# A change to a kernel

A Trainium2 kernel in raw Bass. Each change is traced through the code before it is run; then its result is given, and at the end why.

## The inputs

From the reference program:

~~~python
kernel_name = 'mk_lm_tower_d1_tok_ids2048_r4_417db0'
~~~

The reference program's inputs, by name, type and shape:

~~~text
x: int32 [32, 128]
L0_tok_weight: float32 [32000, 512]
L0_tok_lora_A: float32 [16, 32000]
L0_tok_lora_B: float32 [512, 16]
L0_tok_magnitude: float32 [512]
L0_attn_w_q: float32 [512, 512]
L0_attn_w_k: float32 [512, 512]
L0_attn_w_v: float32 [512, 512]
L0_attn_w_o: float32 [512, 512]
L0_ffn_Wr: float32 [8, 512]
L0_ffn_Wg: float32 [8, 352, 512]
L0_ffn_Wu: float32 [8, 352, 512]
L0_ffn_Wd: float32 [8, 512, 352]
L0_ffn_Wsg: float32 [704, 512]
L0_ffn_Wsu: float32 [704, 512]
L0_ffn_Wsd: float32 [512, 704]
~~~

## The kernel

This version passes the check below. Parts that the changes do not touch are left out, as marked.

~~~python
from contextlib import ExitStack
import concourse.bass as bass
from concourse import mybir
F32 = mybir.dt.float32
F32R = mybir.dt.float32r
BF16 = mybir.dt.bfloat16
I32 = mybir.dt.int32
U32 = mybir.dt.uint32
ALU = mybir.AluOpType
ACT = mybir.ActivationFunctionType
X_AXIS = mybir.AxisListType.X
P = 128
SEQS, T = 32, 128
D = 512
KT = D // P
HEADS, DH = 16, 32
# ... lines 17 to 20 left out
EXPERTS, TOP = 8, 2
# ... lines 22 to 27 left out
HALF = CHUNK // 2
SEQ_GROUP = 4
assert CHUNKS == SEQS
def after(eng, semaphore, value):
    if not isinstance(value, int) or value > 0:
        eng.wait_ge(semaphore, value)
# ... lines 34 to 41 left out
def embed(nc, ids, table, table_c, lora_a, lora_a_t, lora_b_t, magnitude_t, attn_ws, H, rows_i, h_in, wT, w_scale, S_bc, ident, ones):
    with ExitStack() as ctx:
# ... lines 44 to 47 left out
        def sem(name):
            return ctx.enter_context(nc.semaphore(name))
# ... lines 50 to 63 left out
        part = sb("part", [P, 2, KT])
        total = sb("total", [P, KT])
        root = sb("root", [P, KT])
        half = sb("half", [P, KT])
# ... lines 68 to 92 left out
        def _(sp):
# ... lines 94 to 121 left out
        def _(pool):
# ... lines 123 to 130 left out
            def gather(i):
                after(pool, gathered[i % SEQ_GROUP], 16 * (i // SEQ_GROUP))
                at = bass.IndirectOffsetOnAxis(ap=rows_i[:, i:i + 1], axis=0)
# ... lines 134 to 154 left out
        def _(act):
# ... lines 156 to 199 left out
        def _(dve):
# ... lines 201 to 246 left out
            def trip(g):
                first = isinstance(g, int) and g == 0
# ... lines 249 to 282 left out
        def _(pe):
# ... lines 284 to 286 left out
            def lora_half(g, half):
# ... lines 288 to 290 left out
                at = slice(half * D // 2, (half + 1) * D // 2)
                for j in range(SEQ_GROUP):
                    mm = pe.matmul(lora_ps[j][:, at], a_group_t[DH * j:DH * (j + 1), :], b_rep[DH * j:DH * (j + 1), at], start=True, stop=True)
                if half:
                    mm.then_inc(lora_done, 1)
            def products(c, g, q):
                pe.wait_ge(a_lo, 4 + c + 1)
                for k in range(KT):
                    pe.wait_ge(added, c * KT + k + 1)
                    for h in range(2):
                        mm = pe.matmul(norm_ps[k % 2][:, h, 0:HALF], b_split[:, k * P:(k + 1) * P],
# ... lines 302 to 326 left out
            for k in range(KT):
                pe.wait_ge(diagonal, k + 1)
                mm = pe.matmul(misc_ps[:, k * P:(k + 1) * P], ones[:, :], diag[:, k, :], start=(k == 0), stop=(k == KT - 1),
# ... lines 330 to 337 left out
def attend(nc, table, packed, w_stage, router_t, x2_dram, x2T_dram, H, rows_i, h_in, wT, w_scale, S_bc, ident, ones, gate_values, gate_experts):
    with ExitStack() as ctx:
# ... lines 340 to 345 left out
        def sem(name):
            return ctx.enter_context(nc.semaphore(name))
# ... lines 348 to 365 left out
        QT = pair("QT", [P, KT, T])
        K_T = pair("K_T", [P, KT, T])
# ... lines 368 to 391 left out
        S = ps("S", [P, GROUPS, 512])
        bank = [ps(f"bank{i}", [P, 512]) for i in range(4)]
# ... lines 394 to 413 left out
        PROBS_BANK = (1, 0, 1, 2)
# ... lines 415 to 425 left out
        def _(sp):
            sp.dma_start(wr[:, :, :], router_t.rearrange("(k p) e -> p k e", p=P)).then_inc(w_in, 16)
            sp.dma_start(w_stage[:, :], packed[EXPERTS]).then_inc(stage_in, 16)
            def body(ahead, norm, fit, proj, score, out, route):
                if route.yes:
                    sp.wait_ge(x2_done, route.next)
                    sp.dma_start(x2_dram[bass.ds(route.i * T, T), :], x2[route.b][:, :]).then_inc(x2_out[route.b], 16)
                    sp.wait_ge(x2T_done, route.next)
                    sp.dma_start(x2T_dram[bass.ds(route.i, 1), :, :].rearrange("s p d -> (s p) d"),
                                 x2T[route.b][:, :, :].rearrange("p k t -> p (k t)")).then_inc(x2T_out[route.b], 16)
# ... lines 436 to 441 left out
        def _(pool):
# ... lines 443 to 447 left out
            def body(ahead, norm, fit, proj, score, out, route):
                if fit.yes:
                    pool.wait_ge(dequant_done, fit.next)
                    after(pool, spread_done, fit.i - 1)
                    pool.tensor_tensor(diag[fit.b][:, :], ident[:, :], dequant[fit.b][:, 0:1].to_broadcast([P, P]), ALU.mult).then_inc(diag_done, 1)
                    pool.wait_ge(diag_done, fit.next)
                if norm.yes:
                    pool.wait_ge(moments_done, norm.next)
                    after(pool, y_done, norm.i)
                    pool.tensor_tensor(rstd[norm.b][:, 0:1], moments[norm.b][:, 1:2], eps[:, :], ALU.add).then_inc(eps_added, 1)
                    pool.wait_ge(eps_added, norm.next)
                    pool.tensor_tensor(rstd[norm.b][:, 1:2], rstd[norm.b][:, 0:1], minus_half[:, :], ALU.pow).then_inc(rstd_done, 1)
                    pool.wait_ge(rstd_done, norm.next)
                if out.yes:
                    pool.wait_ge(moments2_done, out.next)
                    pool.tensor_tensor(rstd2[:, 0:1], moments2[:, 1:2], eps[:, :], ALU.add).then_inc(eps2_added, 1)
                    pool.wait_ge(eps2_added, out.next)
                    after(pool, x2_done, out.i)
                    pool.tensor_tensor(rstd2[:, 1:2], rstd2[:, 0:1], minus_half[:, :], ALU.pow).then_inc(rstd2_done, 1)
                    pool.wait_ge(rstd2_done, out.next)
                if ahead.yes:
                    if out.yes:
                        pool.wait_ge(x2_done, out.next)
                    pool.wait_ge(h_in[ahead.i % EARLY_ROWS], 16 * (ahead.i // EARLY_ROWS + 1))
                    pool.tensor_tensor(row(H, ahead.i), row(H, ahead.i), S_bc[:, :], ALU.mult).then_inc(rows_scaled, 1)
                    pool.wait_ge(rows_scaled, ahead.next)
                    if EARLY_ROWS <= ahead.i + ROWS_AHEAD < SEQS:
                        add_table_row(pool, table, rows_i, h_in, H, ahead.i + ROWS_AHEAD)
# ... lines 476 to 478 left out
        def _(act):
            def body(ahead, norm, fit, proj, score, out, route):
# ... lines 481 to 529 left out
                if fit.yes:
# ... lines 531 to 535 left out
                    act.activation(scale_bc[:, :], bank[3][:, 0:T], ACT.Copy).then_inc(scale_bc_done, 1)
            steps(act, body)
        @block.vector
        def _(dve):
            dve.tensor_scalar(qk_scale[:, :], w_scale[:, 0:1], w_scale[:, 1:2], DH**-0.5, ALU.mult, ALU.mult).then_inc(dve_const, 1)
# ... lines 541 to 547 left out
            def body(ahead, norm, fit, proj, score, out, route):
# ... lines 549 to 552 left out
                if out.yes:
# ... lines 554 to 556 left out
                    dve.tensor_scalar(dequant2[:, :], absmax2[:, :], QUANT_MIN, 1.0 / QMAX, ALU.max, ALU.mult).then_inc(dequant2_done, 1)
# ... lines 558 to 560 left out
                    dve.tensor_scalar(o_scale[:, :], dequant2[:, :], w_scale[:, 3:4], None, ALU.mult).then_inc(o_scaled, 1)
                bc = scale_bc[:, :].unsqueeze(1).to_broadcast([P, KT, T])
                if proj.yes:
                    dve.wait_ge(scale_bc_done, proj.next)
                    dve.wait_ge(q_done, proj.next)
                    dve.scalar_tensor_tensor(out=QT[proj.b][:, :, :], in0=bank[0][:, :].rearrange("p (k t) -> p k t", k=KT), scalar=qk_scale[:, 0:1],
                                             in1=bc, op0=ALU.mult, op1=ALU.mult).then_inc(QT_done, 1)
# ... lines 568 to 570 left out
                if norm.yes:
                    carry(rows_scaled, norm.next)
                    dve.bn_stats(stats[:, :], row(H, norm.i)).then_inc(stats_done, 1)
                if proj.yes:
                    dve.wait_ge(k_done, proj.next)
                    dve.tensor_tensor(K_T[proj.b][:, :, :], bank[2][:, :].rearrange("p (k t) -> p k t", k=KT), bc, ALU.mult).then_inc(K_scaled, 1)
                if route.yes:
                    dve.wait_ge(logits_done, route.next)
                    dve.tensor_reduce(neg_logit[:, :], bank[3][:, 0:EXPERTS], X_AXIS, ALU.max, negate=True).then_inc(neg_logit_done, 1)
# ... lines 580 to 585 left out
                if out.yes:
# ... lines 587 to 589 left out
                    dve.scalar_tensor_tensor(out=row(H, out.i), in0=bank[2][:, :], scalar=o_scale[:, 0:1], in1=row(H, out.i),
                                             op0=ALU.mult, op1=ALU.add).then_inc(residual_done, 1)
                    carry(residual_done, out.next)
                    dve.bn_stats(stats2[:, :], row(H, out.i)).then_inc(stats2_done, 1)
                if norm.yes:
                    dve.wait_ge(rstd_done, norm.next)
                    after(dve, z_done, norm.i - 1)
                    dve.tensor_scalar(y[norm.b][:, :], row(H, norm.i), moments[norm.b][:, 0:1], rstd[norm.b][:, 1:2], ALU.subtract, ALU.mult).then_inc(y_done, 1)
# ... lines 598 to 600 left out
                if norm.yes:
# ... lines 602 to 605 left out
                    dve.tensor_scalar(dequant[norm.b][:, :], absmax[:, :], QUANT_MIN, 1.0 / QMAX, ALU.max, ALU.mult).then_inc(dequant_done, 1)
                    dve.wait_ge(dequant_done, norm.next)
                    dve.reciprocal(quant[norm.b][:, :], dequant[norm.b][:, :]).then_inc(quant_done, 1)
                if fit.yes:
                    dve.wait_ge(dequant_done, fit.next)
                    after(dve, V_done, fit.i - 1)
                    dve.tensor_scalar(v_scale[fit.b][:, :], dequant[fit.b][:, :], w_scale[:, 2:3], None, ALU.mult).then_inc(v_scaled, 1)
                if route.yes:
# ... lines 614 to 616 left out
                    dve.tensor_scalar(gate[:, :], e_logit[:, :], e_inv[:, 0:1], None, ALU.mult).then_inc(gate_done, 1)
# ... lines 618 to 621 left out
                    dve.tensor_scalar(row(gate_values, route.i), top_v[:, 0:TOP], 1.0, None, ALU.mult).then_inc(gates_kept, 1)
                    dve.wait_ge(top_i_done, route.next)
                    dve.tensor_scalar(row(gate_experts, route.i), top_i[:, 0:TOP], 1.0, None, ALU.mult).then_inc(gates_kept, 1)
                if out.yes:
                    dve.wait_ge(rstd2_done, out.next)
                    after(dve, x2_out[out.b], (out.i // 2) * 16 if isinstance(out.i, int) else (out.i - out.b) * 8)
                    dve.tensor_scalar(x2[out.b][:, :], row(H, out.i), moments2[:, 0:1], rstd2[:, 1:2], ALU.subtract, ALU.mult).then_inc(x2_done, 1)
                if score.yes:
# ... lines 630 to 635 left out
                    dve.tensor_tensor(heads, summed[:, :, :, 0:DH], inv_sum[:, :, :].unsqueeze(3).to_broadcast([P, GROUPS, PER_GROUP, DH]),
                                      ALU.mult).then_inc(attn_done, 1)
# ... lines 638 to 640 left out
        def _(pe):
            pe.wait_ge(const_made, 4)
            pe.wait_ge(w_in, 16)
            def turn(to, tile, identity):
                for k in range(KT):
                    mm = pe.transpose(to[:, k * T:(k + 1) * T], tile[:, k * P:(k + 1) * P], identity[:, :])
                return mm
            def body(ahead, norm, fit, proj, score, out, route):
                def turn_probs(j):
                    pe.wait_ge(exp_done, score.i * GROUPS + j + 1)
                    for m in range(PER_GROUP):
                        mm = pe.transpose(bank[PROBS_BANK[j]][:, m * T:(m + 1) * T], prob[:, j, m * T:(m + 1) * T], ident[:, :])
                    mm.then_inc(prob_turned, 1)
                def heads(j):
                    pe.wait_ge(probT_done, score.i * GROUPS + j + 1)
                    for m in range(PER_GROUP):
                        mm = pe.matmul(S[:, j, m * (DH + 1):(m + 1) * (DH + 1)], probT[:, j, m * T:(m + 1) * T],
                                       VX[score.b][:, j * PER_GROUP + m, :], start=True, stop=True)
                    mm.then_inc(heads_done, 1)
                def project(which, to, done):
                    for m in range(KT):
                        for k in range(KT):
                            mm = pe.matmul(bank[to][:, m * T:(m + 1) * T], wT[which][:, k, m * P:(m + 1) * P], xqT[proj.b][:, k, :],
                                           start=(k == 0), stop=(k == KT - 1))
                    mm.then_inc(done, 1)
# ... lines 666 to 668 left out
                if score.yes:
# ... lines 670 to 672 left out
                    for m in range(KT):
                        for j in range(GROUPS):
                            at = slice(DH * j, DH * (j + 1))
                            mm = pe.matmul(S[:, j, m * T:(m + 1) * T], QT[score.b][at, m, :], K_T[score.b][at, m, :], start=True, stop=True)
                            if m == KT - 1:
                                mm.then_inc(scores_done, 1)
                if route.yes:
                    pe.wait_ge(x2_done, route.next)
                    turn(bank[1], x2[route.b], ident).then_inc(x2_turned, 1)
                if out.yes:
# ... lines 683 to 685 left out
                    turn(bank[0], z2, ident).then_inc(aq_turned, 1)
                if proj.yes:
                    project(1, 2, k_done)
                if route.yes:
# ... lines 690 to 693 left out
                    for k in range(KT):
                        mm = pe.matmul(bank[3][:, 0:EXPERTS], x2T[route.b][:, k, :], wr[:, k, :], start=(k == 0), stop=(k == KT - 1))
                    mm.then_inc(logits_done, 1)
                if score.yes:
                    turn_probs(0)
                if out.yes:
# ... lines 700 to 702 left out
                    for k in range(KT):
                        mm = pe.matmul(bank[2][:, :], aqT[:, k, :], wT[3][:, k, :], start=(k == 0), stop=(k == KT - 1))
                    mm.then_inc(projected, 1)
# ... lines 706 to 713 left out
                if fit.yes:
                    pe.wait_ge(z_done, fit.next)
                    turn(bank[0], z[fit.b], ident).then_inc(xq_turned, 1)
# ... lines 717 to 732 left out
                if fit.yes:
                    pe.wait_ge(xqT_done, fit.next)
                    pe.wait_ge(scale_bc_done, fit.next)
                    for k in range(KT):
                        mm = pe.matmul(bank[3][:, :], xqT[fit.b][:, k, :], wT[2][:, k, :], start=(k == 0), stop=(k == KT - 1))
                    mm.then_inc(v_done, 1)
            steps(pe, body)
ROUTED_F = 352
F_TILES = ((0, 128), (128, 128), (256, 96))
WIDE, NARROW = 64, 32
UP_ORDER = ((0, 128), (128, 128), (256, WIDE), (256 + WIDE, NARROW))
UP_COLS = KT * 2 * ROUTED_F
DOWN_COLS = len(F_TILES) * D
PACKED = UP_COLS + DOWN_COLS
LO_STEPS = (2, 2, 1)
PIECES = ((0, UP_COLS // 2), (UP_COLS // 2, UP_COLS), (UP_COLS, PACKED))
BLOCK = 2 * P
TOKENS = SEQS * T
SHARED_BLOCKS = TOKENS // BLOCK
FULL_BLOCKS = TOP * TOKENS // BLOCK
HALF_BLOCKS = EXPERTS - 1
ROUTED_BLOCKS = FULL_BLOCKS + HALF_BLOCKS
SLOT_TILES = 2 * FULL_BLOCKS + HALF_BLOCKS
def experts(nc, packed, w_stage, x2_dram, x2T_dram, slot_token, y_dram, out, H, ident, ones, gate_values, gate_experts):
    with ExitStack() as ctx:
# ... lines 758 to 761 left out
        def sem(name):
            return ctx.enter_context(nc.semaphore(name))
        w_split = [sb(f"w_split{i}", [P, 2 * PACKED], F32R) for i in range(2)]
        K_COLS, BOTH_FROM, BOTH_TO = 4 * ROUTED_F, 2 * ROUTED_F - 2 * NARROW, 2 * ROUTED_F + 2 * NARROW
        up_all = [w[:, 0:2 * UP_COLS].rearrange("p (k c) -> p k c", k=KT) for w in w_split]
        up_hi = [u[:, :, 0:2 * ROUTED_F] for u in up_all]
        up_narrow = [u[:, :, BOTH_FROM:BOTH_TO] for u in up_all]
        up_lo = [u[:, :, BOTH_TO:K_COLS] for u in up_all]
# ... lines 770 to 777 left out
        xT_hi = [sb(f"xT_hi{i}", [P, KT, BLOCK], F32R) for i in range(2)]
        xT_lo = [sb(f"xT_lo{i}", [P, KT, BLOCK], F32R) for i in range(2)]
        act_g = sb("act_g", [P, 3, BLOCK])
        h = sb("h", [P, 3, BLOCK])
        h_hi = [sb(f"h_hi{i}", [P, 3, BLOCK], F32R) for i in range(2)]
        h_lo = [sb(f"h_lo{i}", [P, 3, BLOCK], F32R) for i in range(2)]
# ... lines 784 to 789 left out
        block_expert = sb("block_expert", [P, ROUTED_BLOCKS], I32)
# ... lines 791 to 794 left out
        E, SE = EXPERTS, EXPERTS * SEQS
# ... lines 796 to 798 left out
        before = early(comb[1], 0, E, SEQS)
# ... lines 800 to 802 left out
        block_no = early(y, 0, ROUTED_BLOCKS, E)
        slot_f = early(y, 512, 1, TOP * SEQS)
        tile_f = early(y, 576, 1, TOP * SEQS)
        block_f = early(y, 640, 1, ROUTED_BLOCKS)
        count = early(y, 700, 1, E)
        count_i = early(y, 708, 1, E, I32)
        past_odd = early(y, 320, HALF_BLOCKS, E)
        odd_no = early(y, 384, 1, HALF_BLOCKS)
# ... lines 811 to 814 left out
        nothing = early(y, 896, 1, SLOT_TILES, I32)
        below = sb("below", [P, P])
        xT_ps = ps("xT_ps", [P, KT, BLOCK])
        up_ps = [ps(f"up_ps{j}", [P, 512]) for j in range(3)]
        down_ps = [ps(f"down_ps{j}", [P, 512]) for j in range(2)]
        route_ps = ps("route_ps", [P, 512])
        made, masked, plan, counted, blocks_known = sem("made"), sem("masked"), sem("plan"), sem("counted"), sem("blocks_known")
        table_zeroed, scattered, table_in = sem("table_zeroed"), sem("scattered"), sem("table_in")
        stage_in = [sem(f"stage_in{i}") for i in range(3)]
        w_hi_done = [sem(f"w_hi_done{i}") for i in range(3)]
        w_lo_done = [sem(f"w_lo_done{i}") for i in range(3)]
        rows_in = [sem(f"rows_in{i}") for i in range(2)]
# ... lines 827 to 843 stand in the diff
            return 1 if kind == "H" else 2
        def split(tile, kind):
            return tile[:, :, 0:tiles(kind) * P].rearrange("p k (r t) -> p k r t", r=tiles(kind))
        def turned(odd, kind):
            return split(xT_ps, kind) if kind in ("B", "H") else xr[odd][:, :, :].rearrange("p r (k t) -> p k r t", k=KT)
        def w_buffer(odd, kind):
            return (odd + 1) % 2 if kind in ("B", "H") else 0
        def each_block(eng, body, after_first=None, after_second=None, after_fourth=None):
            body(0, 0, "A", None, "A")
            if after_first:
                after_first()
            body(1, 1, "A", "A", "A")
            if after_second:
                after_second()
            body(2, 0, "A", "A", "A")
            body(3, 1, "A", "A", "A")
            if after_fourth:
                after_fourth()
            with eng.Fori(0, (B_FROM - 6) // 2) as m:
                for u in range(2):
# ... lines 864 to 881 stand in the diff
            body(N - 1, 0, "C", "C", None)
        @block.sync
        def _(sp):
            def load_weights(w, expert):
                for piece, (a, b) in enumerate(PIECES):
                    after(sp, w_lo_done[piece], w * LO_STEPS[piece])
                    sp.dma_start(w_stage[:, a:b], packed[bass.ds(expert, 1), :, a:b].rearrange("e p c -> (e p) c")).then_inc(stage_in[piece], 16)
            def load_rows(n, odd, first):
# ... lines 890 to 902 stand in the diff
            sp.dma_start(slot_token.rearrange("(p c) x -> p (c x)", p=P), nothing[:, 0, :]).then_inc(table_zeroed, 16)
            load_rows(2, 0, 0)
            load_rows(3, 1, 0)
            sp.wait_ge(blocks_known, 1)
            block_weights(0)
            with sp.Fori(0, (SHARED_BLOCKS - 4) // 2) as m:
                for u in range(2):
# ... lines 910 to 919 stand in the diff
            load_weights(LAST_W, EXPERTS + 1)
            store_rows(ROUTED_BLOCKS - 3)
            load_rows(C_FROM + 1, 1 - C_FROM % 2, C_FROM)
            store_rows(ROUTED_BLOCKS - 2)
            store_rows(ROUTED_BLOCKS - 1)
            with sp.Fori(0, (SHARED_BLOCKS - 2) // 2) as m:
                for u in range(2):
                    load_rows(m * 2 + (C_FROM + 2 + u), u % 2 ^ (C_FROM % 2), C_FROM)
            def store_out(i):
                sp.wait_ge(combined, (i + 1) * TOP)
                sp.dma_start(out[bass.ds(i, 1), :, :].rearrange("s p d -> (s p) d"), row(H, i)).then_inc(out_stored, 16)
            with sp.Fori(0, SEQS) as i:
                store_out(i)
            sp.wait_ge(out_stored, 16 * SEQS)
            sp.wait_ge(y_stored, 16 * ROUTED_BLOCKS)
        @block.gpsimd
        def _(pool):
            pool.iota(expert_no, pattern=[[1, E], [0, SEQS]], base=0, channel_multiplier=0, allow_small_or_imprecise_dtypes=True).then_inc(made, 1)
            pool.iota(block_no[:, 0:FULL_BLOCKS, :], pattern=[[2, FULL_BLOCKS], [0, E]], base=0, channel_multiplier=0,
                      allow_small_or_imprecise_dtypes=True).then_inc(made, 1)
            pool.iota(block_no[:, FULL_BLOCKS:, :], pattern=[[1, HALF_BLOCKS], [0, E]], base=2 * FULL_BLOCKS, channel_multiplier=0,
# ... lines 941 to 949 left out
            pool.wait_ge(plan, 1)
            for t in range(TOP):
                for i in range(SEQS):
                    pool.indirect_dma_start(out=slot_token, out_offset=bass.IndirectOffsetOnAxis(ap=table_i[:, t * SEQS + i:t * SEQS + i + 1], axis=0),
                                            in_=token_i[:, i:i + 1], in_offset=None).then_inc(scattered, 16)
            pool.wait_ge(scattered, 16 * TOP * SEQS)
            pool.dma_start(slot_tokens[:, :], slot_token.rearrange("(p c) x -> p (c x)", p=P)).then_inc(table_in, 16)
            pool.wait_ge(table_in, 16)
            for r in range(ROUTED_BLOCKS):
                n = B_FROM + r
                if r < 2:
# ... lines 961 to 968 stand in the diff
            for i in range(SEQS):
                after(pool, combined, (i - 1) * TOP)
                for t in range(TOP):
                    pool.indirect_dma_start(out=comb[i % 2][:, t, :], out_offset=None, in_=y_dram,
                                            in_offset=bass.IndirectOffsetOnAxis(ap=slot_i[:, t * SEQS + i:t * SEQS + i + 1], axis=0)).then_inc(comb_in[i % 2], 16)
        @block.scalar
        def _(act):
            def turned_hi(n, odd, kind):
                if kind in ("B", "H"):
                    act.wait_ge(x_turned, n - B_FROM + 1)
                elif kind == "A":
                    act.wait_ge(rows_in[odd], (n - odd) * 8 + 16)
                else:
                    act.wait_ge(rows_in[odd], (n - C_FROM - (1 - odd)) * 8 + 16 + B_FROM * 8)
                after(act, up_done, (n - 1) * 3)
                act.activation(split(xT_hi[odd], kind), turned(odd, kind), ACT.Copy).then_inc(xT_hi_done, 1)
            def weights_hi(w, piece, buffer):
                after(act, stage_in[piece], w * 16)
                act.activation(hi_part(piece, buffer), staged(piece), ACT.Copy).then_inc(w_hi_done[piece], 1)
            def take_y(n, kind):
                if kind == "B":
# ... lines 990 to 1018 stand in the diff
                    weights_hi(w, 2, buffer)
            weights_hi(0, 0, 0)
            weights_hi(0, 1, 0)
            turned_hi(0, 0, "A")
            weights_hi(0, 2, 0)
            each_block(act, body)
        @block.vector
        def _(dve):
            def turned_lo(n, odd, kind):
                dve.wait_ge(xT_hi_done, n + 1)
                after(dve, up_done, (n - 1) * 3)
                dve.tensor_tensor(split(xT_lo[odd], kind), turned(odd, kind), split(xT_hi[odd], kind).bitcast(F32), ALU.subtract).then_inc(xT_lo_done, 1)
            def weights_lo(w, piece, buffer):
                dve.wait_ge(w_hi_done[piece], w + 1)
                whole, hi = staged(piece), hi_part(piece, buffer).bitcast(F32)
                if piece == 2:
                    dve.tensor_tensor(down_lo[buffer], whole, hi, ALU.subtract).then_inc(w_lo_done[piece], 1)
                else:
                    k = slice(2 * piece, 2 * piece + 2)
                    dve.tensor_tensor(up_lo[buffer][:, k, :], whole[:, :, 0:BOTH_FROM], hi[:, :, 0:BOTH_FROM], ALU.subtract).then_inc(w_lo_done[piece], 1)
                    dve.tensor_tensor(up_narrow[buffer][:, k, 2 * NARROW:4 * NARROW], whole[:, :, BOTH_FROM:2 * ROUTED_F],
                                      hi[:, :, BOTH_FROM:2 * ROUTED_F], ALU.subtract).then_inc(w_lo_done[piece], 1)
# ... lines 1041 to 1066 left out
            def plan_experts():
# ... lines 1068 to 1080 left out
                dve.tensor_copy(block_expert[:, :], block_f[:, 0, :]).then_inc(blocks_known, 1)
            def plan_slots():
# ... lines 1083 to 1101 left out
                for t in range(TOP):
                    did(dve.tensor_tensor(hot[t], hot[t], upto, ALU.mult))
                    did(dve.tensor_reduce(slot_f[:, 0, t * SEQS:(t + 1) * SEQS], hot[t].rearrange("p e s -> p s e"), X_AXIS, ALU.add))
# ... lines 1105 to 1107 left out
                did(dve.tensor_scalar(tile_f[:, 0, :], tile_f[:, 0, :], float(1 - P * SLOT_TILES), None, ALU.mult))
                did(dve.scalar_tensor_tensor(out=tile_f[:, 0, :], in0=slot_f[:, 0, :], scalar=float(SLOT_TILES), in1=tile_f[:, 0, :],
                                             op0=ALU.mult, op1=ALU.add))
                dve.tensor_copy(table_i[:, :], tile_f[:, 0, :]).then_inc(plan, 1)
            def take_y(n, kind):
                if kind in ("B", "H"):
                    dve.wait_ge(down_done, n * 2 + 1)
                    after(dve, y_stored, (n - B_FROM) * 16)
                    dve.tensor_copy(y[:, 0, :], down_ps[0][:, :]).then_inc(y_taken, 3 - tiles(kind))
                elif kind:
                    first = 0 if kind == "A" else C_FROM
                    for r in range(2):
                        i = (n - first) * 2 + r
                        dve.wait_ge(down_done, n * 2 + r + 1)
                        dve.tensor_tensor(row(H, i), row(H, i), down_ps[r][:, :], ALU.add).then_inc(y_taken, 1)
            def combine(i, odd):
                dve.wait_ge(comb_in[odd], (i - odd) * TOP * 8 + TOP * 16)
                for t in range(TOP):
                    if t:
# ... lines 1127 to 1159 stand in the diff
                if kind == "C" and kind_before == "C":
                    dve.wait_ge(y_taken, n * 2)
                    if not isinstance(n, int) or n > C_FROM + 1:
                        for r in range(2):
                            combine((n - (C_FROM + 1)) * 2 + r, r)
            weights_lo(0, 0, 0)
            weights_lo(0, 1, 0)
            turned_lo(0, 0, "A")
            weights_lo(0, 2, 0)
            plan_choices()
            each_block(dve, body, plan_blocks, plan_experts, plan_slots)
            take_y(N - 1, "C")
            dve.wait_ge(y_taken, 2 * N)
            for i in range(SEQS - 2, SEQS):
                combine(i, i % 2)
        @block.tensor
        def _(pe):
            def count_choices():
                pe.wait_ge(masked, 2)
                pe.wait_ge(counted, 3)
                flat = chosen.rearrange("p e s -> p (e s)")
                pe.matmul(route_ps[:, 0:SE], below[:, :], flat, start=True, stop=True)
                pe.matmul(route_ps[:, SE:2 * SE], ones[:, :], flat, start=True, stop=True).then_inc(masked, 1)
            def three(out, a_hi, a_lo, b_hi, b_lo, first, last):
# ... lines 1184 to 1216 stand in the diff
                for r in range(tiles(kind)):
                    after(pe, y_taken, n * 2)
                    for j, (_, f) in enumerate(F_TILES):
                        c = j * D
                        mm = three(down_ps[r][:, :], h_hi[odd][0:f, j, r * P:(r + 1) * P], h_lo[odd][0:f, j, r * P:(r + 1) * P],
                                   down_hi[buffer][0:f, c:c + D], down_lo[buffer][0:f, c:c + D], j == 0, j == 2)
                    mm.then_inc(down_done, 3 - tiles(kind))
# ... lines 1224 to 1237 stand in the diff
                        mm = pe.transpose(xT_ps[:, k, r * P:(r + 1) * P], xr[odd][:, r, k * P:(k + 1) * P], ident[:, :])
                mm.then_inc(x_turned, 1)
            each_block(pe, body, count_choices)
            down(N - 1, 0, "C", LAST_W, 0)
def tower(nc, a, out):
    x2_dram = nc.dram_tensor("x2_rows", [TOKENS, D], F32, kind="Internal").ap()
    x2T_dram = nc.dram_tensor("x2_turned", [SEQS, P, D], F32, kind="Internal").ap()
    y_dram = nc.dram_tensor("slot_rows", [SLOT_TILES * P, D], F32, kind="Internal").ap()
    slot_token = nc.dram_tensor("slot_token", [SLOT_TILES * P, 1], I32, kind="Internal").ap()
    with ExitStack() as ctx:
        def sb(name, shape, dt=F32):
            return ctx.enter_context(nc.sbuf_tensor(name, shape, dt))
        H = sb("H", [P, SEQS, D])
        ident, ones = sb("ident", [P, P]), sb("ones", [P, P])
        gate_values, gate_experts = sb("gate_values", [P, SEQS, TOP]), sb("gate_experts", [P, SEQS, TOP])
        w_stage = sb("w_stage", [P, PACKED])
        with ExitStack() as attention:
            wT = [attention.enter_context(nc.sbuf_tensor(f"wT_{n}", [P, KT, D], BF16)) for n in "qkvo"]
            w_scale = attention.enter_context(nc.sbuf_tensor("w_scale", [P, 4], F32))
            S_bc = attention.enter_context(nc.sbuf_tensor("S_bc", [P, D], F32))
            rows_i = attention.enter_context(nc.sbuf_tensor("rows_i", [P, SEQS], I32))
# ... lines 1259 to 1263 left out
def kernel(x, L0_tok_weight, L0_tok_lora_A, L0_tok_lora_B, L0_tok_magnitude, L0_attn_w_q, L0_attn_w_k, L0_attn_w_v, L0_attn_w_o,
# ... lines 1265 to 1279 left out
    both = packed[:, :, :UP_COLS].reshape(n, P, KT, 2 * ROUTED_F)
    for start, f in UP_ORDER:
        for half, w in enumerate((gates, ups)):
            at = 2 * start + half * f
# ... lines 1284 to 1305 left out
~~~

## The check

Each version is built for the chip and then run in the instruction-level simulator with its race detector on. The run must end, and the outputs must be finite and agree with the reference within bounds. A version can fail by a data race, a semaphore race, a deadlock, NaN or inf, wrong values, a read of memory that it has not written, or a refusal by the build. The simulator fills memory that was never written with NaN and refuses most reads of bytes that still belong to an earlier tile.

## Change 1, to the kernel above

~~~diff
--- before.py
+++ after.py
@@ -827,17 +827,30 @@
         rows_gathered = [sem(f"rows_gathered{i}") for i in range(2)]
         x_turned, xT_hi_done, xT_lo_done = sem("x_turned"), sem("xT_hi_done"), sem("xT_lo_done")
         up_done, silu_done, h_done, h_hi_done, h_lo_done = sem("up_done"), sem("silu_done"), sem("h_done"), sem("h_hi_done"), sem("h_lo_done")
-        tail_added = sem("tail_added")
+        tail_added, h_turned = sem("tail_added"), sem("h_turned")
+        both_half = up_ps[0][:, :].rearrange("p (a g f) -> p a g f", a=2, g=2)
+        gate_half, up_half = both_half[:, :, 0, :], both_half[:, :, 1, :]
+        tail_half = 2 * WIDE + 2 * NARROW
+        def turns_before(n):
+            return ROUTED[:n - B_FROM].count("H")
         down_done, y_taken, y_stored = sem("down_done"), sem("y_taken"), sem("y_stored")
         comb_in = [sem(f"comb_in{i}") for i in range(2)]
         combined, out_stored = sem("combined"), sem("out_stored")
         block = ctx.enter_context(nc.Block())
         B_FROM = SHARED_BLOCKS
-        H_FROM = B_FROM + FULL_BLOCKS
         C_FROM = B_FROM + ROUTED_BLOCKS
         N = C_FROM + SHARED_BLOCKS
         LAST_W = ROUTED_BLOCKS + 1
-        assert (C_FROM - B_FROM) % 2 == 1 and B_FROM % 2 == 0 and FULL_BLOCKS % 2 == 0
+        ROUTED = ("BBBBH" * HALF_BLOCKS + "B" * (FULL_BLOCKS - 4 * HALF_BLOCKS))
+        assert len(ROUTED) == ROUTED_BLOCKS and ROUTED.count("B") == FULL_BLOCKS
+        def plan_no(r):
+            return ROUTED[:r].count("B") if ROUTED[r] == "B" else FULL_BLOCKS + ROUTED[:r].count("H")
+        def first_tile(r):
+            no = plan_no(r)
+            return 2 * no if ROUTED[r] == "B" else FULL_BLOCKS + no
+        def kind_of(n):
+            return "A" if n < B_FROM else ROUTED[n - B_FROM] if n < C_FROM else "C"
+        assert (C_FROM - B_FROM) % 2 == 1 and B_FROM % 2 == 0
         def w_of(n, kind):
             return 0 if kind == "A" else LAST_W if kind == "C" else n - (B_FROM - 1)
         def tiles(kind):
@@ -864,18 +877,8 @@
                     body(m * 2 + (4 + u), u, "A", "A", "A")
             body(B_FROM - 2, 0, "A", "A", "A")
             body(B_FROM - 1, 1, "A", "A", "B")
-            body(B_FROM, 0, "B", "A", "B")
-            body(B_FROM + 1, 1, "B", "B", "B")
-            with eng.Fori(0, (FULL_BLOCKS - 4) // 2) as m:
-                for u in range(2):
-                    body(m * 2 + (B_FROM + 2 + u), u, "B", "B", "B")
-            body(H_FROM - 2, 0, "B", "B", "B")
-            body(H_FROM - 1, 1, "B", "B", "H")
-            body(H_FROM, 0, "H", "B", "H")
-            for n in range(H_FROM + 1, C_FROM - 1):
-                body(n, n % 2, "H", "H", "H")
-            body(C_FROM - 1, 0, "H", "H", "C")
-            body(C_FROM, 1, "C", "H", "C")
+            for n in range(B_FROM, C_FROM + 1):
+                body(n, n % 2, kind_of(n), kind_of(n - 1), kind_of(n + 1))
             with eng.Fori(0, (SHARED_BLOCKS - 2) // 2) as m:
                 for u in range(2):
                     body(m * 2 + (C_FROM + 1 + u), u % 2, "C", "C", "C")
@@ -890,13 +893,11 @@
                 after(sp, xT_lo_done, n - 1)
                 sp.dma_start(xr[odd][:, :, :], x2T_dram[bass.ds((n - first) * 2, 2), :, :].rearrange("s p d -> p s d")).then_inc(rows_in[odd], 16)
             def block_weights(r):
-                load_weights(r + 1, sp.value_load(block_expert[0:1, bass.ds(r, 1)], min_val=0, max_val=EXPERTS - 1))
+                load_weights(r + 1, sp.value_load(block_expert[0:1, bass.ds(plan_no(r), 1)], min_val=0, max_val=EXPERTS - 1))
             def store_rows(r):
                 sp.wait_ge(y_taken, (r + B_FROM + 1) * 2)
-                if isinstance(r, int) and r >= FULL_BLOCKS:
-                    sp.dma_start(y_dram[bass.ds((r + FULL_BLOCKS) * P, P), :], y[:, 0, :]).then_inc(y_stored, 16)
-                else:
-                    sp.dma_start(y_dram[bass.ds(r * BLOCK, BLOCK), :].rearrange("(a p) d -> p a d", p=P), y[:, :, :]).then_inc(y_stored, 16)
+                count = tiles(ROUTED[r])
+                sp.dma_start(y_dram[bass.ds(first_tile(r) * P, count * P), :].rearrange("(a p) d -> p a d", p=P), y[:, 0:count, :]).then_inc(y_stored, 16)
             load_rows(0, 0, 0)
             load_rows(1, 1, 0)
             sp.wait_ge(made, 6)
@@ -910,10 +911,7 @@
                     load_rows(m * 2 + (4 + u), u, 0)
             for r in range(1, 3):
                 block_weights(r)
-            with sp.Fori(0, FULL_BLOCKS) as r:
-                block_weights(r + 3)
-                store_rows(r)
-            for r in range(FULL_BLOCKS, ROUTED_BLOCKS - 3):
+            for r in range(ROUTED_BLOCKS - 3):
                 block_weights(r + 3)
                 store_rows(r)
             load_rows(C_FROM, C_FROM % 2, C_FROM)
@@ -961,8 +959,8 @@
                     pool.wait_ge(xT_lo_done, n - 1)
                 else:
                     pool.wait_ge(x_turned, r - 1)
-                for a in range(2 if r < FULL_BLOCKS else 1):
-                    tile = 2 * min(r, FULL_BLOCKS) + max(r - FULL_BLOCKS, 0) + a
+                for a in range(tiles(ROUTED[r])):
+                    tile = first_tile(r) + a
                     pool.indirect_dma_start(out=xr[n % 2][:, a, :], out_offset=None, in_=x2_dram,
                                             in_offset=bass.IndirectOffsetOnAxis(ap=slot_tokens[:, tile:tile + 1], axis=0)).then_inc(rows_gathered[n % 2], 16)
             pool.wait_ge(y_stored, 16 * ROUTED_BLOCKS)
@@ -990,29 +988,47 @@
                     act.wait_ge(down_done, n * 2 + 2)
                     after(act, y_stored, (n - B_FROM) * 16)
                     act.activation(y[:, 1, :], down_ps[1][:, :], ACT.Copy).then_inc(y_taken, 1)
+            def silu_full(n, odd):
+                for j, (_, f) in enumerate(F_TILES):
+                    act.wait_ge(up_done, n * 3 + j + 1)
+                    after(act, h_done, (n - 1) * 4 + j + 1 + j // 2)
+                    wide = WIDE if j == 2 else f
+                    act.activation(act_g[0:wide, j, :], up_ps[j][0:wide, 0:BLOCK], ACT.Silu).then_inc(silu_done, 1)
+                    if j == 2:
+                        act.activation(act_g[WIDE:P, j, :], up_ps[j][WIDE:P, BLOCK:2 * BLOCK], ACT.Copy).then_inc(silu_done, 1)
+                        act.wait_ge(tail_added, n * 2 + 1)
+                        act.activation(act_g[WIDE:f, j, :], act_g[WIDE:f, j, :], ACT.Silu).then_inc(silu_done, 1)
+                    act.wait_ge(h_done, n * 4 + j + 1 + j // 2)
+                    after(act, down_done, (n - 1) * 2)
+                    act.activation(h_hi[odd][0:f, j, :], h[0:f, j, :], ACT.Copy).then_inc(h_hi_done, 1)
+            def silu_half(n):
+                act.wait_ge(up_done, n * 3 + 1)
+                after(act, h_done, n * 4)
+                act.activation(act_g[:, 0, :].rearrange("p (a f) -> p a f", a=2), gate_half, ACT.Silu).then_inc(silu_done, 1)
+                act.wait_ge(up_done, n * 3 + 3)
+                act.activation(act_g[:, 1, 0:WIDE], up_ps[1][:, 0:WIDE], ACT.Silu).then_inc(silu_done, 1)
+                act.activation(act_g[:, 1, WIDE:WIDE + NARROW], up_ps[1][:, 2 * WIDE:2 * WIDE + NARROW], ACT.Silu).then_inc(silu_done, 3)
+            def turned_h_hi(n, odd):
+                act.wait_ge(h_turned, turns_before(n) + 1)
+                after(act, down_done, (n - 1) * 2)
+                act.activation(h_hi[odd][:, 0:2, 0:P], up_ps[2][:, 0:2 * P].rearrange("p (j t) -> p j t", j=2), ACT.Copy).then_inc(h_hi_done, 2)
+                act.activation(h_hi[odd][0:96, 2, 0:P], up_ps[2][0:96, 2 * P:3 * P], ACT.Copy).then_inc(h_hi_done, 1)
             def body(n, odd, kind, kind_before, kind_after):
                 if kind_after:
                     turned_hi(n + 1, 1 - odd, kind_after)
-                new = kind_after in ("B", "H") or (kind, kind_after) == ("H", "C")
+                if kind_before == "H":
+                    turned_h_hi(n - 1, 1 - odd)
+                new = kind_after in ("B", "H") or (kind, kind_after) == ("B", "C")
                 w = w_of(n + 1, kind_after) if new else None
                 buffer = w_buffer(1 - odd, kind_after) if new else None
                 if new:
                     act.wait_ge(up_done, n * 3)
                     weights_hi(w, 0, buffer)
                     weights_hi(w, 1, buffer)
-                cols = tiles(kind) * P
-                for j, (_, f) in enumerate(F_TILES):
-                    act.wait_ge(up_done, n * 3 + j + 1)
-                    after(act, h_done, (n - 1) * 4 + j + 1 + j // 2)
-                    wide = WIDE if j == 2 else f
-                    act.activation(act_g[0:wide, j, 0:cols], up_ps[j][0:wide, 0:cols], ACT.Silu).then_inc(silu_done, 1)
-                    if j == 2:
-                        act.activation(act_g[WIDE:P, j, 0:cols], up_ps[j][WIDE:P, BLOCK:BLOCK + cols], ACT.Copy).then_inc(silu_done, 1)
-                        act.wait_ge(tail_added, n * 2 + 1)
-                        act.activation(act_g[WIDE:f, j, 0:cols], act_g[WIDE:f, j, 0:cols], ACT.Silu).then_inc(silu_done, 1)
-                    act.wait_ge(h_done, n * 4 + j + 1 + j // 2)
-                    after(act, down_done, (n - 1) * 2)
-                    act.activation(h_hi[odd][0:f, j, 0:cols], h[0:f, j, 0:cols], ACT.Copy).then_inc(h_hi_done, 1)
+                if kind == "H":
+                    silu_half(n)
+                else:
+                    silu_full(n, odd)
                 take_y(n - 1, kind_before)
                 if new:
                     act.wait_ge(down_done, n * 2)
@@ -1127,33 +1143,54 @@
                         dve.wait_ge(combined, i * TOP + t)
                     dve.scalar_tensor_tensor(out=row(H, i), in0=comb[odd][:, t, :], scalar=gate_values[:, bass.ds(i, 1), t],
                                              in1=row(H, i), op0=ALU.mult, op1=ALU.add).then_inc(combined, 1)
+            def gate_full(n, odd):
+                for j, (_, f) in enumerate(F_TILES):
+                    dve.wait_ge(silu_done, n * 5 + j + 1 + j // 2)
+                    after(dve, h_lo_done, (n - 1) * 3 + j + 1)
+                    if j < 2:
+                        dve.tensor_tensor(h[0:f, j, :], act_g[0:f, j, :], up_ps[j][0:f, BLOCK:2 * BLOCK], ALU.mult).then_inc(h_done, 1)
+                    else:
+                        after(dve, h_done, (n - 1) * 4 + 4)
+                        dve.tensor_tensor(act_g[WIDE:f, j, :], act_g[WIDE:f, j, :], up_ps[j][0:NARROW, BLOCK:2 * BLOCK],
+                                          ALU.add).then_inc(tail_added, 1)
+                        dve.tensor_tensor(h[WIDE:f, j, :], act_g[f:P, j, :], up_ps[j][NARROW:2 * NARROW, BLOCK:2 * BLOCK],
+                                          ALU.add).then_inc(tail_added, 1)
+                        dve.tensor_tensor(h[0:WIDE, j, :], act_g[0:WIDE, j, :], up_ps[j][WIDE:P, 0:BLOCK], ALU.mult).then_inc(h_done, 1)
+                        dve.wait_ge(silu_done, n * 5 + 5)
+                        dve.wait_ge(tail_added, n * 2 + 2)
+                        dve.tensor_tensor(h[WIDE:f, j, :], act_g[WIDE:f, j, :], h[WIDE:f, j, :], ALU.mult).then_inc(h_done, 1)
+                    dve.wait_ge(h_hi_done, n * 3 + j + 1)
+                    dve.tensor_tensor(h_lo[odd][0:f, j, :], h[0:f, j, :], h_hi[odd][0:f, j, :].bitcast(F32), ALU.subtract).then_inc(h_lo_done, 1)
+            def gate_half_rows(n):
+                rows = h[:, :, :].rearrange("p j t -> p (j t)")
+                dve.wait_ge(silu_done, n * 5 + 1)
+                dve.tensor_tensor(rows[:, 0:2 * P].rearrange("p (a f) -> p a f", a=2), act_g[:, 0, :].rearrange("p (a f) -> p a f", a=2), up_half,
+                                  ALU.mult).then_inc(h_done, 1)
+                dve.wait_ge(silu_done, n * 5 + 5)
+                dve.tensor_tensor(rows[:, 2 * P:2 * P + WIDE], act_g[:, 1, 0:WIDE], up_ps[1][:, WIDE:2 * WIDE], ALU.mult).then_inc(tail_added, 2)
+                dve.tensor_tensor(rows[:, 2 * P + WIDE:ROUTED_F], act_g[:, 1, WIDE:WIDE + NARROW], up_ps[1][:, 2 * WIDE + NARROW:2 * WIDE + 2 * NARROW],
+                                  ALU.mult).then_inc(h_done, 3)
+            def turned_h_lo(n, odd):
+                dve.wait_ge(h_hi_done, n * 3 + 3)
+                for count, at, rows in ((2, 0, P), (3, 2, 96)):
+                    turned_h = up_ps[2][0:rows, at * P:count * P].rearrange("p (j t) -> p j t", j=count - at)
+                    dve.tensor_tensor(h_lo[odd][0:rows, at:count, 0:P], turned_h, h_hi[odd][0:rows, at:count, 0:P].bitcast(F32),
+                                      ALU.subtract).then_inc(h_lo_done, count - at)
             def body(n, odd, kind, kind_before, kind_after):
                 if kind_after:
                     turned_lo(n + 1, 1 - odd, kind_after)
-                new = kind_after in ("B", "H") or (kind, kind_after) == ("H", "C")
+                if kind_before == "H":
+                    turned_h_lo(n - 1, 1 - odd)
+                new = kind_after in ("B", "H") or (kind, kind_after) == ("B", "C")
                 w = w_of(n + 1, kind_after) if new else None
                 buffer = w_buffer(1 - odd, kind_after) if new else None
                 if new:
                     weights_lo(w, 0, buffer)
                     weights_lo(w, 1, buffer)
-                cols = tiles(kind) * P
-                for j, (_, f) in enumerate(F_TILES):
-                    dve.wait_ge(silu_done, n * 5 + j + 1 + j // 2)
-                    after(dve, h_lo_done, (n - 1) * 3 + j + 1)
-                    if j < 2:
-                        dve.tensor_tensor(h[0:f, j, 0:cols], act_g[0:f, j, 0:cols], up_ps[j][0:f, BLOCK:BLOCK + cols], ALU.mult).then_inc(h_done, 1)
-                    else:
-                        after(dve, h_done, (n - 1) * 4 + 4)
-                        dve.tensor_tensor(act_g[WIDE:f, j, 0:cols], act_g[WIDE:f, j, 0:cols], up_ps[j][0:NARROW, BLOCK:BLOCK + cols],
-                                          ALU.add).then_inc(tail_added, 1)
-                        dve.tensor_tensor(h[WIDE:f, j, 0:cols], act_g[f:P, j, 0:cols], up_ps[j][NARROW:2 * NARROW, BLOCK:BLOCK + cols],
-                                          ALU.add).then_inc(tail_added, 1)
-                        dve.tensor_tensor(h[0:WIDE, j, 0:cols], act_g[0:WIDE, j, 0:cols], up_ps[j][WIDE:P, 0:cols], ALU.mult).then_inc(h_done, 1)
-                        dve.wait_ge(silu_done, n * 5 + 5)
-                        dve.wait_ge(tail_added, n * 2 + 2)
-                        dve.tensor_tensor(h[WIDE:f, j, 0:cols], act_g[WIDE:f, j, 0:cols], h[WIDE:f, j, 0:cols], ALU.mult).then_inc(h_done, 1)
-                    dve.wait_ge(h_hi_done, n * 3 + j + 1)
-                    dve.tensor_tensor(h_lo[odd][0:f, j, 0:cols], h[0:f, j, 0:cols], h_hi[odd][0:f, j, 0:cols].bitcast(F32), ALU.subtract).then_inc(h_lo_done, 1)
+                if kind == "H":
+                    gate_half_rows(n)
+                else:
+                    gate_full(n, odd)
                 take_y(n - 1, kind_before)
                 if new:
                     weights_lo(w, 2, buffer)
@@ -1184,33 +1221,57 @@
                 pe.matmul(out, a_hi, b_hi, start=first, stop=False)
                 pe.matmul(out, a_hi, b_lo, start=False, stop=False)
                 return pe.matmul(out, a_lo, b_hi, start=False, stop=last)
-            def up(n, odd, kind, w, buffer):
-                cols = tiles(kind) * P
+            def up_full(n, odd, kind_before, w, buffer):
                 pe.wait_ge(xT_lo_done, n + 1)
                 for piece in range(2):
                     pe.wait_ge(w_lo_done[piece], (w + 1) * LO_STEPS[piece])
                 def part(out, at, f, k, first, last):
                     hi, lo = up_hi[buffer][:, k, at:at + f], up_lo[buffer][:, k, at:at + f]
-                    return three(out, hi, lo, xT_hi[odd][:, k, 0:cols], xT_lo[odd][:, k, 0:cols], first, last)
+                    return three(out, hi, lo, xT_hi[odd][:, k, :], xT_lo[odd][:, k, :], first, last)
                 for j in range(2):
                     after(pe, h_done, (n - 1) * 4 + j + 1)
                     for half in range(2):
                         for k in range(KT):
-                            mm = part(up_ps[j][:, half * BLOCK:half * BLOCK + cols], j * 2 * P + half * P, P, k, k == 0, k == KT - 1)
+                            mm = part(up_ps[j][:, half * BLOCK:(half + 1) * BLOCK], j * 2 * P + half * P, P, k, k == 0, k == KT - 1)
                     mm.then_inc(up_done, 1)
                 after(pe, h_done, (n - 1) * 4 + 3)
+                if kind_before == "H":
+                    pe.wait_ge(h_lo_done, n * 3)
                 wide_at = 2 * 2 * P
                 for k in range(KT):
-                    part(up_ps[2][:, 0:cols], wide_at, 2 * WIDE, k, k == 0, k == KT - 1)
+                    part(up_ps[2][:, 0:BLOCK], wide_at, 2 * WIDE, k, k == 0, k == KT - 1)
                 for k in range(KT):
                     if k:
-                        pe.matmul(up_ps[2][0:2 * NARROW, BLOCK:BLOCK + cols], up_narrow[buffer][:, k - 1, 0:2 * NARROW], xT_lo[odd][:, k - 1, 0:cols],
+                        pe.matmul(up_ps[2][0:2 * NARROW, BLOCK:2 * BLOCK], up_narrow[buffer][:, k - 1, 0:2 * NARROW], xT_lo[odd][:, k - 1, :],
                                   start=False, stop=False)
                     if k == KT - 1:
-                        pe.matmul(up_ps[2][0:2 * NARROW, BLOCK:BLOCK + cols], up_narrow[buffer][:, k, 0:2 * NARROW], xT_lo[odd][:, k, 0:cols],
+                        pe.matmul(up_ps[2][0:2 * NARROW, BLOCK:2 * BLOCK], up_narrow[buffer][:, k, 0:2 * NARROW], xT_lo[odd][:, k, :],
                                   start=False, stop=False)
-                    mm = pe.matmul(up_ps[2][:, BLOCK:BLOCK + cols], up_narrow[buffer][:, k, :], xT_hi[odd][:, k, 0:cols], start=(k == 0), stop=(k == KT - 1))
+                    mm = pe.matmul(up_ps[2][:, BLOCK:2 * BLOCK], up_narrow[buffer][:, k, :], xT_hi[odd][:, k, :], start=(k == 0), stop=(k == KT - 1))
                 mm.then_inc(up_done, 1)
+            def up_half_block(n, odd, w, buffer):
+                pe.wait_ge(xT_lo_done, n + 1)
+                for piece in range(2):
+                    pe.wait_ge(w_lo_done[piece], (w + 1) * LO_STEPS[piece])
+                pe.wait_ge(h_done, (n - 1) * 4 + 2)
+                tail = tail_half + 4 * P
+                for k in range(KT):
+                    x_hi, x_lo, w_all = xT_hi[odd][:, k, 0:P], xT_lo[odd][:, k, 0:P], up_all[buffer][:, k, :]
+                    pe.matmul(up_ps[0][:, :], x_hi, w_all[:, 0:4 * P], start=(k == 0), stop=False)
+                    pe.matmul(up_ps[1][:, 0:tail_half], x_hi, w_all[:, 4 * P:tail], start=(k == 0), stop=False)
+                    pe.matmul(up_ps[0][:, :], x_hi, up_lo[buffer][:, k, 0:4 * P], start=False, stop=False)
+                    pe.matmul(up_ps[1][:, 0:2 * WIDE], x_hi, up_lo[buffer][:, k, 4 * P:BOTH_FROM], start=False, stop=False)
+                    pe.matmul(up_ps[1][:, 2 * WIDE:tail_half], x_hi, up_narrow[buffer][:, k, 2 * NARROW:4 * NARROW], start=False, stop=False)
+                    wide = pe.matmul(up_ps[0][:, :], x_lo, w_all[:, 0:4 * P], start=False, stop=(k == KT - 1))
+                    last = pe.matmul(up_ps[1][:, 0:tail_half], x_lo, w_all[:, 4 * P:tail], start=False, stop=(k == KT - 1))
+                wide.then_inc(up_done, 1)
+                last.then_inc(up_done, 2)
+            def turn_h(n):
+                pe.wait_ge(h_done, n * 4 + 4)
+                rows = h[:, :, :].rearrange("p j t -> p (j t)")
+                for j, (start, f) in enumerate(F_TILES):
+                    mm = pe.transpose(up_ps[2][0:f, j * P:(j + 1) * P], rows[:, start:start + f], ident[:, :])
+                mm.then_inc(h_turned, 1)
             def down(n, odd, kind, w, buffer):
                 pe.wait_ge(h_lo_done, n * 3 + 3)
                 pe.wait_ge(w_lo_done[2], w + 1)
@@ -1224,14 +1285,16 @@
             def body(n, odd, kind, kind_before, kind_after):
                 if kind_after in ("B", "H"):
                     turn(n + 1, 1 - odd, kind_after)
-                up(n, odd, kind, w_of(n, kind), w_buffer(odd, kind))
+                if kind_before == "H":
+                    turn_h(n - 1)
+                if kind == "H":
+                    up_half_block(n, odd, w_of(n, kind), w_buffer(odd, kind))
+                else:
+                    up_full(n, odd, kind_before, w_of(n, kind), w_buffer(odd, kind))
                 if kind_before:
                     down(n - 1, 1 - odd, kind_before, w_of(n - 1, kind_before), w_buffer(1 - odd, kind_before))
             def turn(n, odd, kind):
-                if kind == "H":
-                    pe.wait_ge(rows_gathered[odd], FULL_BLOCKS * 16 + ((n - H_FROM) // 2 + 1) * 16)
-                else:
-                    pe.wait_ge(rows_gathered[odd], (n - B_FROM - odd) * 16 + 32)
+                pe.wait_ge(rows_gathered[odd], 16 * sum(tiles(ROUTED[r]) for r in range(odd, n - B_FROM + 1, 2)))
                 after(pe, xT_lo_done, n)
                 for r in range(tiles(kind)):
                     for k in range(KT):
~~~

### Trace

1. Hunks in order.
- New semaphore `h_turned`, views `gate_half`/`up_half` of `up_ps[0]`, `ROUTED` = "BBBBH"×7 + "BBBB" (39 blocks), `plan_no`, `first_tile`, `kind_of`.
- `each_block`: blocks n = 16..55 unrolled; H at r = 4, 9, …, 34 (n = 20, 25, …), each between two B blocks.
- SP and Pool: `block_weights`, `store_rows` and gathers go through `plan_no`/`first_tile`.
- ACT: `silu_full`, `silu_half`, `turned_h_hi` (`act_g`, `up_ps[0..2]`, `h_hi`).
- DVE: `gate_full`, `gate_half_rows`, `turned_h_lo` (`h`, `h_lo`, `up_ps`).
- PE: `up_full`, `up_half_block`, `turn_h`, new `rows_gathered` count.

2. Indices. r=4: `plan_no` 32, `first_tile` 64, equal to the old tile r+FULL_BLOCKS for the first half block. r=5: `plan_no` 4, tile 8. r=34: 38, tile 70 < SLOT_TILES 71. r=38 is B with tile 62; n=54 is B, so `("B","C")` matches. `rows_gathered` for n=16: 16×2=32; n=17: range(1,2,2) gives 32; n=20: r=0,2,4 gives 16×5=80, which is what Pool issues on parity 0. `value_load` now runs 39 times unrolled; the Trainium skill does not say how many registers that may use.

3. Increments per H block: `silu_done` 1+1+3=5, `h_done` 1+3=4, `tail_added` 2, `up_done` 1+2=3, `h_hi_done` 2+1=3, `h_lo_done` 2+1=3, `down_done` 3−1=2, `y_taken` 2. All equal a full block's totals, so cumulative counts hold. Among the targets used against H: `up_done` 61, 63; `silu_done` 101, 105; `h_done` 84; `h_lo_done` 63; `h_hi_done` 63. Each is a value the count lands on. Block 21 also waits for `h_done` 81, 82, 83 and `h_lo_done` 61, 62, 63; some are stepped over by a +3 or +2, but earlier waits on the same engines (84 on PE and, through `h_turned`, on ACT) already cover the `h_done` ones.

4. Is there a cycle at n=21? PE: `turn(22)`, `turn_h(20)` needs `h_done` 84 from DVE body 20. ACT: `turned_hi(22)`, then `turned_h_hi(20)` needs `h_turned` 1. DVE: `turned_lo(22)`, then `turned_h_lo(20)` needs `h_hi_done` 63. PE `up_full(21)` waits `h_lo_done` 63 before bank 2; DVE supplies it before `gate_full(21)`. `turned_h_hi`'s `down_done` ≥ 38 comes from `down(18)`. The chain unwinds without a loop.

5. `up_half_block(20)` overwrites `up_ps[0]`, `up_ps[1]`. `h_done` ≥ 78 means block 19's j=0 and j=1 multiplies finished, and these waited on the Silus. Closed by `pe.wait_ge(h_done, (n - 1) * 4 + 2)`. Accumulation: `start=(k == 0)` on the first matmul of each bank covers all later columns (0:512 and 0:192); later pieces add. Column layout from `UP_ORDER`: gate/up 128 each twice, then wide gate 512:576, wide up 576:640, narrow gate 640:672, narrow up 672:704. In `up_ps[1]` this gives 0:64, 64:128, 128:160, 160:192, as ACT and DVE read them. Outputs are at most 512 columns.

6. `turn_h(20)` writes `up_ps[2]`, last read by block 19's j=2 work; `h_done` ≥ 84 needs every increment up to block 20's, block 19's four included. The second ACT read and DVE read of that bank are separated by `h_hi_done` ≥ 63, and PE's rewrite by `h_lo_done` ≥ 63. `gate_full(21)` writing `h` waits for `h_lo_done`, which follows `h_hi_done` and `h_turned`, so the transposes have read `h`. `[0:96]` rows of the third transpose match what is read.

7. `silu_half(20)` writes `act_g[:,0,:]` and `act_g[:,1,0:96]` after `h_done` ≥ 80; block 19's readers are done. In `silu_full(21)`, j=1 overwrites `act_g[:,1,:]`, read by the multiply that increments only `tail_added`. PE's `up_done` follows `h_done` ≥ 84 from the next DVE instruction; whether the detector counts that as covering the earlier one is uncertain, and the same holds for `turn_h` reading `rows[:, 256:320]`. A possible race, resting on in-order completion on DVE.

8. `gate_half_rows(20)` writes `h` as `rows[:, 0:352]`, that is `h[:,0,:]` and `h[:,1,0:96]`. The removed loop carried `after(dve, h_lo_done, (n - 1) * 3 + j + 1)` before each write to `h`; `gate_full` keeps it, `gate_half_rows` has only `silu_done` waits. Who last read those bytes?
- ACT, `h_hi` copies of block 19, j=0 and j=1. DVE waited `h_hi_done` ≥ 58, 59 in `gate_full(19)`, so these are ordered.
- DVE itself, the `h_lo` subtractions of block 19 reading `h[:,0,:]`, `h[:,1,:]`, completing as `h_lo_done` 58, 59.

9. Does any chain reach `h_lo_done` ≥ 58 before the first write? DVE waits after `gate_full(19)` include: `take_y(18)` on `down_done` 37, where `down(18)` waited `h_lo_done` ≥ 57 only; `turned_lo(21)` on `xT_hi_done`, `up_done`; `weights_lo` on `w_hi_done`; `silu_done` 101. ACT's side: `up_done` 61 from `up_half_block(20)`, which precedes `down(19)` on PE and waits `h_done` 78; `h_done` ≥ 80; `weights_hi(w,2)` in body 19 waits `down_done` 38, again `down(18)`. The wait for `h_lo_done` 60 sits in `down(19)`, issued after `up_half_block(20)`. No semaphore wait names the `h_lo` completions.

10. What remains is indirect. `h_done` 78 is incremented by the j=1 multiply, issued after the j=0 `h_lo` subtraction; `h_done` 80 comes from the last j=2 multiply, issued after the j=1 subtraction. ACT waits for 80, then signals `silu_done` 101, which DVE waits for. If completion of a later DVE instruction implies completion of earlier ones, both reads are ordered. The Trainium skill, "PSUM — Partial Sum Buffer", states that the VectorE queue is strict FIFO. Completion of an instruction signalled by semaphore, several instructions behind the read, on such a queue orders the write-after-read. The j=2 subtraction reads `h[:,2,:]`, flat columns 512:768, which `rows[:, 0:352]` does not touch. The suspicion closes through `after(act, h_done, n * 4)`, and step 7's doubt closes by the same rule.

11. Write-after-read on `h_lo[odd]`/`h_hi[odd]` for H: `down(18)` read buffer 0; `after(act, down_done, (n - 1) * 2)` = 38 covers it, and DVE follows via `h_hi_done`. PSUM banks within H: ACT reads `up_ps[0]` at `up_done` 61 while PE's last matmul writes `up_ps[1]`, another bank. DVE reads bank 0 after `silu_done` 101 and bank 1 after 105, when both ACT reads are issued and the last is complete. `up_full(21)` follows `turn_h`'s `h_done` ≥ 84.

12. Operands: `x_hi`, `w_all` are both F32R, with roles swapped; transposes are fp32 into PSUM; each DVE instruction has one PSUM input; partitions start at 0. Weight buffers: `weights_hi(w,0)` waits `up_done` n×3, complete for H by `last`. `y_stored`: one store in flight, since `take_y` waits for the previous one.

13. Weighing. No deadlock, index fault or illegal operand was found. The remaining risks are a detector that does not treat same-engine completion as in-order (steps 7 and 10), the stepped-over `h_lo_done` 61 wait, and registers for unrolled `value_load`. The riskiest new access is the write of `h` in `gate_half_rows`, closed by `after(act, h_done, n * 4)` through `silu_done`. The forecast is a pass, with a data race as the likeliest alternative.

Verdict before the run: it passes the check (chance of passing: 57 in 100).

### Result

The version passed the check. It also gave the right result on a Trainium2 chip.

## Why change 1 passed

A near version failed with a data race:

~~~text
PsumBankConflict: PSUM bank conflict (core 0): DVE READ(up_ps2) and the earlier Activation READ(up_ps2) both use PSUM bank 4, partitions 0-31, and nothing orders them: the earlier instruction is Activation instruction #1286 and engine DVE is only synchronized with Activation instructions through #1285.
Prior Instruction I-8210 : ACT Activation out=[dt.float32r@h_hi0_set+512:[[768, 96], [1, 128]]] in=[dt.float32@up_ps2_set+256:[[512, 96], [1, 128]], 0, 1, 0] func=ActivationFunctionType.Copy  update:S[h_hi_done]++1
[cut]
~~~

From that version to this one:

~~~diff
--- before.py
+++ after.py
@@ -1172,6 +1172,6 @@
                                   ALU.mult).then_inc(h_done, 3)
             def turned_h_lo(n, odd):
+                dve.wait_ge(h_hi_done, n * 3 + 3)
                 for count, at, rows in ((2, 0, P), (3, 2, 96)):
-                    dve.wait_ge(h_hi_done, n * 3 + count)
                     turned_h = up_ps[2][0:rows, at * P:count * P].rearrange("p (j t) -> p j t", j=count - at)
                     dve.tensor_tensor(h_lo[odd][0:rows, at:count, 0:P], turned_h, h_hi[odd][0:rows, at:count, 0:P].bitcast(F32),
~~~

The tightest place is the new use of `up_ps[2]` for the turned half block. `turn_h` writes it, `turned_h_hi` reads it twice on ACT (columns 0:256, adding 2 to `h_hi_done`, then 256:384, adding 1), and `turned_h_lo` reads it twice on DVE. The deciding rule comes from the Trainium skill, "PSUM — Partial Sum Buffer": two engines may not use one bank and quadrant at once, reads against reads included, even at disjoint columns.

`dve.wait_ge(h_hi_done, n * 3 + 3)` before the loop keeps it: for n=20 the value 63 is reached only when the second ACT copy has completed.

The near version waited `n * 3 + count` inside the loop, so its first subtraction waited for 62. That orders the `h_hi` data it reads, but not the second copy. The message names that copy: I-8210 reads `up_ps2_set+256`, 96 partitions by 128, with `h_hi_done` ++1, and DVE is synchronized only through #1285. The DVE instruction is not printed; it is likely the first subtraction, on columns 0:256. Message and page agree.

The passing kernel had no turned `h`; its DVE reads of `up_ps[2]` followed a `silu_done` wait covering both ACT reads.

The trace in hindsight. The forecast was right. Step 6 decided it: `h_hi_done` ≥ 63 separates the ACT and DVE reads of `up_ps[2]`. Step 13 ranked that access below the `h` write.

Step 3 is loose in "some are stepped over": `h_done` runs 80, 81, 84, skipping 82 and 83; `h_lo_done` runs 60, 62, 63, skipping 61. 

Steps 7 and 10 inferred in-order DVE completion from the FIFO queue; the page states queue order only. The simulator accepted both orderings and the stepped-over waits, the build accepted 39 unrolled `value_load` calls, and the chip run was right, which proves no general rule. Step 2 took the meaning of plan numbers from the old indices, the planning lines being left out.

To carry over. When ACT and DVE both read one PSUM bank in pieces, check that the later engine's first read waits for the earlier engine's last read of that bank, not only for the piece whose data it needs.
